# First version of a fused graph-attention layer kernel in raw Bass: layernorm, projection, masked attention over a dense adjacency, output projection and MLP, with hand-placed semaphores on five engines

A Trainium2 kernel in raw Bass, reviewed for correctness before it was run.

## The reference

~~~python
import numpy as np
import jax
import jax.numpy as jnp
def _softmax(x, axis=-1):
    return jax.nn.softmax(x, axis=axis)
def _gelu(x):
    return jax.nn.gelu(x, approximate=True)
def _silu(x):
    return jax.nn.silu(x)
def _sigmoid(x):
    return jax.nn.sigmoid(x)
def _layernorm(x, axis=-1, eps=1e-05):
    m = jnp.mean(x, axis=axis, keepdims=True)
    v = jnp.var(x, axis=axis, keepdims=True)
    return (x - m) / jnp.sqrt(v + eps)
def _scatter_add(tgt, idx, src, axis=0):
    return tgt.at[idx].add(src)
def _segment_sum(src, seg, n):
    return jax.ops.segment_sum(src, seg, n)
kernel_name = 'mk_adj_seq_d1_adj_r2_f25e41'
def setup_inputs(seed: int=0):
    np.random.seed(seed)
    _w = jnp.asarray
    def _rec_inputs():
        import jax
        import jax.numpy as jnp
        _gk = jax.random.key(seed)
        x = -0.0005207 + 1.001 * jax.random.normal(jax.random.fold_in(_gk, 1), (8192, 256), jnp.float32)
        _w = (1.0 + jnp.arange(8192, dtype=jnp.float32)) ** (-0.5)
        _w = _w / _w.mean()
        _pij = jnp.clip(0.000244141 * _w[:, None] * _w[None, :], 0.0, 1.0)
        _a = jax.random.uniform(jax.random.fold_in(_gk, 2), (8192, 8192)) < _pij
        adj = _a.astype(jnp.int32)
        return (x, adj)
    x, adj = _rec_inputs()
    def _L0_gnn_setup():
        import jax, jax.numpy as jnp
        import numpy as np
        N, DIM = (2048, 256)
        F_OUT = DIM // 8
        HID = int(DIM * 2.0)
        ALPHA = 0.2
        MASK_VAL = -9000000000000000.0
        def _layernorm(x, g, b, eps=1e-05):
            mu = x.mean(-1, keepdims=True)
            var = ((x - mu) ** 2).mean(-1, keepdims=True)
            return (x - mu) * jax.lax.rsqrt(var + eps) * g + b
        key = jax.random.key(seed)
        ks = jax.random.split(key, 8)
        x = jax.random.normal(ks[0], (N, DIM), jnp.float32)
        adj = jax.random.randint(ks[1], (N, N), 0, 2, jnp.int32)
        W = jax.random.normal(ks[2], (DIM, F_OUT), jnp.float32) * 0.1
        a = jax.random.normal(ks[3], (2 * F_OUT, 1), jnp.float32) * 0.1
        fc_w = jax.random.normal(ks[4], (DIM, F_OUT), jnp.float32) * 0.1
        fc_b = jnp.zeros((DIM,), jnp.float32)
        ln1_g = jnp.ones((DIM,), jnp.float32)
        ln1_b = jnp.zeros((DIM,), jnp.float32)
        ln2_g = jnp.ones((DIM,), jnp.float32)
        ln2_b = jnp.zeros((DIM,), jnp.float32)
        fc1_w = jax.random.normal(ks[5], (HID, DIM), jnp.float32) * 0.05
        fc1_b = jnp.zeros((HID,), jnp.float32)
        fc2_w = jax.random.normal(ks[6], (DIM, HID), jnp.float32) * 0.05
        fc2_b = jnp.zeros((DIM,), jnp.float32)
        return dict(x=x, adj=adj, W=W, a=a, fc_w=fc_w, fc_b=fc_b, ln1_g=ln1_g, ln1_b=ln1_b, ln2_g=ln2_g, ln2_b=ln2_b, fc1_w=fc1_w, fc1_b=fc1_b, fc2_w=fc2_w, fc2_b=fc2_b)
    _L0_gnn_all = _L0_gnn_setup()
    _L0_gnn_in = {k: v for k, v in _L0_gnn_all.items() if k in ('W', 'a', 'fc_w', 'fc_b', 'ln1_g', 'ln1_b', 'ln2_g', 'ln2_b', 'fc1_w', 'fc1_b', 'fc2_w', 'fc2_b')}
    del _L0_gnn_all
    return {'x': x, 'adj': adj, 'L0_gnn_W': _L0_gnn_in['W'], 'L0_gnn_a': _L0_gnn_in['a'], 'L0_gnn_fc_w': _L0_gnn_in['fc_w'], 'L0_gnn_fc_b': _L0_gnn_in['fc_b'], 'L0_gnn_ln1_g': _L0_gnn_in['ln1_g'], 'L0_gnn_ln1_b': _L0_gnn_in['ln1_b'], 'L0_gnn_ln2_g': _L0_gnn_in['ln2_g'], 'L0_gnn_ln2_b': _L0_gnn_in['ln2_b'], 'L0_gnn_fc1_w': _L0_gnn_in['fc1_w'], 'L0_gnn_fc1_b': _L0_gnn_in['fc1_b'], 'L0_gnn_fc2_w': _L0_gnn_in['fc2_w'], 'L0_gnn_fc2_b': _L0_gnn_in['fc2_b']}
def reference(x, adj, L0_gnn_W, L0_gnn_a, L0_gnn_fc_w, L0_gnn_fc_b, L0_gnn_ln1_g, L0_gnn_ln1_b, L0_gnn_ln2_g, L0_gnn_ln2_b, L0_gnn_fc1_w, L0_gnn_fc1_b, L0_gnn_fc2_w, L0_gnn_fc2_b):
    import jax
    import jax.numpy as jnp
    def _L0_gnn_ref(x, adj, W, a, fc_w, fc_b, ln1_g, ln1_b, ln2_g, ln2_b, fc1_w, fc1_b, fc2_w, fc2_b):
        import jax, jax.numpy as jnp
        import numpy as np
        N, DIM = (2048, 256)
        F_OUT = DIM // 8
        HID = int(DIM * 2.0)
        ALPHA = 0.2
        MASK_VAL = -9000000000000000.0
        def _layernorm(x, g, b, eps=1e-05):
            mu = x.mean(-1, keepdims=True)
            var = ((x - mu) ** 2).mean(-1, keepdims=True)
            return (x - mu) * jax.lax.rsqrt(var + eps) * g + b
        h = _layernorm(x, ln1_g, ln1_b)
        Wh = h @ W
        f_src = Wh @ a[:F_OUT, 0]
        f_dst = Wh @ a[F_OUT:, 0]
        e = f_src[:, None] + f_dst[None, :]
        e = jnp.where(e >= 0, e, ALPHA * e)
        att = jax.nn.softmax(jnp.where(adj > 0, e, MASK_VAL), axis=1)
        h_prime = att @ Wh
        attn_out = h_prime @ fc_w.T + fc_b
        x = x + attn_out
        h2 = _layernorm(x, ln2_g, ln2_b)
        m = jax.nn.gelu(h2 @ fc1_w.T + fc1_b, approximate=False)
        m = m @ fc2_w.T + fc2_b
        return x + m
    x = _L0_gnn_ref(x, adj, L0_gnn_W, L0_gnn_a, L0_gnn_fc_w, L0_gnn_fc_b, L0_gnn_ln1_g, L0_gnn_ln1_b, L0_gnn_ln2_g, L0_gnn_ln2_b, L0_gnn_fc1_w, L0_gnn_fc1_b, L0_gnn_fc2_w, L0_gnn_fc2_b)
    return x
_drawn_inputs = setup_inputs
def setup_inputs(seed=0):
    import zlib
    import numpy as np
    out = dict(_drawn_inputs(seed))
    spreads = {'L0_gnn_fc_b': (0.0, 0.1),
     'L0_gnn_ln1_g': (1.0, 0.2),
     'L0_gnn_ln1_b': (0.0, 0.1),
     'L0_gnn_ln2_g': (1.0, 0.2),
     'L0_gnn_ln2_b': (0.0, 0.1),
     'L0_gnn_fc1_b': (0.0, 0.1),
     'L0_gnn_fc2_b': (0.0, 0.1)}
    factors = {}
    for name, (base, spread) in spreads.items():
        noise = np.random.default_rng([zlib.crc32(name.encode()), seed]).standard_normal(out[name].shape)
        drawn = base * np.exp(spread * noise) if base else spread * noise
        out[name] = jnp.asarray(drawn.astype(out[name].dtype))
    for name, factor in factors.items():
        out[name] = (out[name] * factor).astype(out[name].dtype)
    return out
~~~

## The kernel

A first version; none has passed the check yet.

The kernel computes the whole layer in one launch. A node phase normalises x, projects it and keeps Wh and the source and target scores. An attention phase then streams the adjacency in 1024-column chunks, transposes it on TensorE, and splits it into a positive and a negative side of the leaky ReLU, so that the softmax factorises into row and column exponentials and two mask matmuls. The weighted Wh is cut into three bf16 parts to keep fp32 accuracy. The finishing work of row group g-1 (fold, divide, projection, layernorm, MLP, store) is interleaved with the units of group g.

~~~python
from contextlib import ExitStack
import concourse.bass as bass
from concourse import mybir
F32 = mybir.dt.float32
BF16 = mybir.dt.bfloat16
ALU = mybir.AluOpType
ACT = mybir.ActivationFunctionType
AX_X = mybir.AxisListType.X
RMAX = bass.bass_isa.ReduceOp.max
P = 128
ALPHA = 0.2
EPS = 1e-5
PARTS = 3
STEEP = 2.0 ** 40
def build_gat(nc, x, adj, w, w_t, a_pair, fc_t, fc_b, ln1_gb, ln2_gb, fc1_t, fc1_b, fc2_t, fc2_b, out):
    N, DIM = x.shape
    F = w.shape[1]
    FO = F + 1
    HID = fc1_t.shape[1]
    KC = DIM // P
    HC = HID // P
    JB = N // P
    ROWS = 512
    RB = ROWS // P
    GROUPS = N // ROWS
    UNIT = 4
    UNITS = JB // UNIT
    CHUNKS = UNITS // 2
    CCOLS = N // CHUNKS
    RING = 4
    AHEAD = RING - 1
    W3 = PARTS * FO
    CONSTS = 6
    CONSTS_ALL = CONSTS + PARTS + 2
    NODE_STEPS = 7
    ATT_STEPS = 8
    BAT = 16
    x_v = x.rearrange("(n p) d -> p n d", p=P)
    adj_v = adj.rearrange("(n p) j -> p n j", p=P)
    out_v = out.rearrange("(n p) d -> p n d", p=P)
    with ExitStack() as ctx:
        def sb(name, shape, dt=F32):
            return ctx.enter_context(nc.sbuf_tensor(name, shape, dt))
        def pb(name, shape, dt=F32):
            return ctx.enter_context(nc.psum_tensor(name, shape, dt))
        def sem(name):
            return ctx.enter_context(nc.semaphore(name))
        w_aug = sb("w_aug", [P, KC, F + 2])
        w_src = sb("w_src", [P, KC, P])
        w_tr = sb("w_tr", [F, DIM])
        a_sd = sb("a_sd", [F, 2])
        fc_sb = sb("fc_sb", [F, DIM])
        fcb_row = sb("fcb_row", [P, DIM])
        fc2b_row = sb("fc2b_row", [P, DIM])
        ln1 = sb("ln1", [P, 2, KC])
        ln2 = sb("ln2", [P, 2, KC])
        fc1_sb = sb("fc1_sb", [P, KC, HID])
        fc1b = sb("fc1b", [P, HC])
        fc2_sb = sb("fc2_sb", [P, HC, DIM])
        ident = sb("ident", [P, P])
        identb = sb("identb", [P, P], BF16)
        ones_n = sb("ones_n", [P, P])
        fold3 = sb("fold3", [W3, FO])
        minus_half = sb("minus_half", [P, RB])
        eps = sb("eps", [P, RB])
        wh = sb("wh", [P, JB, FO])
        sd = sb("sd", [P, 2, JB])
        s_rows = sb("s_rows", [P, N])
        steep_d = sb("steep_d", [P, JB])
        edge = sb("edge", [P, 2])
        edge_all = sb("edge_all", [P, 2])
        neg_d = sb("neg_d", [P, JB])
        d_shift = sb("d_shift", [P, JB])
        s_top = sb("s_top", [P, JB])
        s_guard = sb("s_guard", [P, JB])
        row_args = sb("row_args", [P, 2, JB])
        row_scale = sb("row_scale", [P, 2, JB])
        col_scale = sb("col_scale", [P, 2, JB])
        wh_sum = sb("wh_sum", [P, F])
        mean_row = sb("mean_row", [P, F])
        vals = [sb(f"vals{k}", [P, JB, W3], BF16) for k in range(2)]
        cut = [sb(f"cut{k}", [P, BAT, FO]) for k in range(2)]
        masks = [sb(f"masks{k}", [P, RB, CCOLS], BF16) for k in range(RING)]
        above = [sb(f"above{k}", [P, UNIT, ROWS], BF16) for k in range(2)]
        pos = [sb(f"pos{k}", [P, UNIT, ROWS], BF16) for k in range(2)]
        neg = [sb(f"neg{k}", [P, UNIT, ROWS], BF16) for k in range(2)]
        sums = sb("sums", [W3, 2, ROWS])
        scaled = [sb(f"scaled{k}", [P, RB, FO]) for k in range(2)]
        total = sb("total", [P, RB, FO])
        lonely = sb("lonely", [P, RB])
        lonely_mean = sb("lonely_mean", [P, RB, F])
        denom = sb("denom", [P, RB])
        inv_denom = sb("inv_denom", [P, RB])
        numer = sb("numer", [P, RB, F])
        att = sb("att", [P, RB, F])
        att_t = sb("att_t", [F, ROWS])
        x_in = [sb(f"x_in{k}", [P, RB, DIM]) for k in range(2)]
        x_fcb = x_in[1]
        x_mid = sb("x_mid", [P, RB, DIM])
        x_fc2b = sb("x_fc2b", [P, RB, DIM])
        h_n = sb("h_n", [P, RB, DIM])
        h_t = sb("h_t", [P, KC, ROWS])
        act_t = sb("act_t", [P, HC, ROWS])
        y_out = sb("y_out", [P, RB, DIM])
        stats = [sb(f"stats{k}", [P, RB, 6]) for k in range(2)]
        mean_var = [sb(f"mean_var{k}", [P, RB, 2]) for k in range(2)]
        var_eps = sb("var_eps", [P, RB])
        rstd = [sb(f"rstd{k}", [P, RB]) for k in range(2)]
        flipped = [pb(f"flipped{k}", [P, UNIT, ROWS], BF16) for k in range(2)]
        acc = [pb(f"acc{k}", [P, ROWS]) for k in range(2)]
        tail = [pb(f"tail{k}", [P, ROWS]) for k in range(2)]
        w_landed = sem("w_landed")
        gb_landed = sem("gb_landed")
        tail_w_landed = sem("tail_w_landed")
        x_landed = [sem(f"x_landed{k}") for k in range(2)]
        consts = sem("consts")
        wa_ready = sem("wa_ready")
        wa_saved = sem("wa_saved")
        stat_step = sem("stat_step")
        stats_done = sem("stats_done")
        rstd_step = sem("rstd_step")
        rstd_done = sem("rstd_done")
        normed = sem("normed")
        h_flipped = sem("h_flipped")
        h_t_done = sem("h_t_done")
        projected = sem("projected")
        s_saved = sem("s_saved")
        wh_saved = sem("wh_saved")
        node_step = sem("node_step")
        edges_local = sem("edges_local")
        edges_done = sem("edges_done")
        scales_ready = sem("scales_ready")
        wh_summed = sem("wh_summed")
        mean_ready = sem("mean_ready")
        mean_saved = sem("mean_saved")
        cut_step = sem("cut_step")
        vals_ready = sem("vals_ready")
        adj_landed = [sem(f"adj_landed{k}") for k in range(RING)]
        mask_ready = sem("mask_ready")
        chunk_flipped = sem("chunk_flipped")
        unit_flipped = sem("unit_flipped")
        above_ready = sem("above_ready")
        pos_ready = sem("pos_ready")
        neg_ready = sem("neg_ready")
        unit_added = sem("unit_added")
        sums_saved = sem("sums_saved")
        folded = sem("folded")
        att_step = sem("att_step")
        att_flipped = sem("att_flipped")
        att_t_ready = sem("att_t_ready")
        proj_ready = sem("proj_ready")
        x_fcb_ready = sem("x_fcb_ready")
        x_mid_ready = sem("x_mid_ready")
        stats2_step = sem("stats2_step")
        stats2_done = sem("stats2_done")
        rstd2_step = sem("rstd2_step")
        rstd2_done = sem("rstd2_done")
        x_fc2b_ready = sem("x_fc2b_ready")
        normed2 = sem("normed2")
        h2_flipped = sem("h2_flipped")
        h2_t_done = sem("h2_t_done")
        fc1_ready = sem("fc1_ready")
        gelu_done = sem("gelu_done")
        fc2_ready = sem("fc2_ready")
        y_ready = sem("y_ready")
        y_stored = sem("y_stored")
        x2_landed = sem("x2_landed")
        def over_groups(eng, body):
            body(0, first=True)
            with eng.Fori(1, GROUPS - 1) as g:
                body(g)
            body(GROUPS - 1, last=True)
        def over_pairs(eng, body):
            body(0, first=True)
            with eng.Fori(1, GROUPS // 2 - 1) as i:
                body(i)
            body(GROUPS // 2 - 1, last=True)
        block = ctx.enter_context(nc.Block())
        @block.sync
        def _(sp):
            def load_x(k, n):
                return sp.dma_start(x_in[k][:], x_v[:, bass.ds(n * RB, RB), :])
            load_x(0, 0).then_inc(x_landed[0], 16)
            sp.dma_start(w_aug[:, :, 0:F], w.rearrange("(c p) f -> p c f", p=P)).then_inc(w_landed, 16)
            sp.dma_start(w_tr[:], w_t).then_inc(w_landed, 16)
            sp.dma_start(a_sd[:], a_pair).then_inc(w_landed, 16)
            load_x(1, 1).then_inc(x_landed[1], 16)
            sp.dma_start(ln1[:], ln1_gb).then_inc(gb_landed, 16)
            sp.dma_start(ln2[:], ln2_gb).then_inc(gb_landed, 16)
            sp.dma_start(fc1b[:], fc1_b).then_inc(gb_landed, 16)
            sp.dma_start(fc_sb[:], fc_t).then_inc(tail_w_landed, 16)
            sp.dma_start(fc1_sb[:], fc1_t.rearrange("(c p) h -> p c h", p=P)).then_inc(tail_w_landed, 16)
            sp.dma_start(fc2_sb[:], fc2_t.rearrange("(c p) d -> p c d", p=P)).then_inc(tail_w_landed, 16)
            sp.dma_start(fcb_row[:], fc_b.to_broadcast([P, DIM])).then_inc(tail_w_landed, 16)
            sp.dma_start(fc2b_row[:], fc2_b.to_broadcast([P, DIM])).then_inc(tail_w_landed, 16)
            with sp.Fori(1, GROUPS // 2) as i:
                for k in range(2):
                    sp.wait_ge(normed, i * 2 + k - 1)
                    load_x(k, i * 2 + k).then_inc(x_landed[k], 16)
            def store(q, part):
                half = RB // 2
                sp.wait_ge(y_ready, q * 2 + part + 1)
                sp.dma_start(out_v[:, bass.ds(q * RB + part * half, half), :],
                             y_out[:, part * half:(part + 1) * half, :]).then_inc(y_stored, 16)
            def finish(q):
                sp.wait_ge(x_fcb_ready, q)
                load_x(0, q).then_inc(x2_landed, 16)
                store(q, 0)
                store(q, 1)
            sp.wait_ge(normed, GROUPS)
            with sp.Fori(0, GROUPS) as q:
                finish(q)
            sp.wait_ge(y_stored, 16 * 2 * GROUPS)
        @block.gpsimd
        def _(pool):
            def load_chunk(g, c):
                pool.dma_start(masks[c % RING][:], adj_v[:, bass.ds(g * RB, RB), c * CCOLS:(c + 1) * CCOLS])\
                    .then_inc(adj_landed[c % RING], 16)
            for c in range(AHEAD):
                load_chunk(0, c)
            nc.gpsimd.memset(ident[:], 0.0).then_inc(consts, 1)
            nc.gpsimd.memset(fold3[:], 0.0).then_inc(consts, 1)
            nc.gpsimd.memset(minus_half[:], -0.5).then_inc(consts, 1)
            nc.gpsimd.memset(eps[:], EPS).then_inc(consts, 1)
            nc.gpsimd.memset(wh[:], 1.0).then_inc(consts, 1)
            nc.gpsimd.memset(ones_n[:], 1.0 / N).then_inc(consts, 1)
            pool.wait_ge(consts, CONSTS)
            nc.gpsimd.affine_select(out=ident[:], in_=ident[:], compare_op=ALU.not_equal, fill=1.0,
                                    base=0, pattern=[[-1, P]], channel_multiplier=1).then_inc(consts, 1)
            for part in range(PARTS):
                nc.gpsimd.affine_select(out=fold3[:], in_=fold3[:], compare_op=ALU.not_equal, fill=1.0,
                                        base=-part * FO, pattern=[[-1, FO]], channel_multiplier=1)\
                    .then_inc(consts, 1)
                pool.wait_ge(consts, CONSTS + 2 + part)
            nc.gpsimd.tensor_copy(identb[:], ident[:]).then_inc(consts, 1)
            def inverse_deviation(step, base, mv, to, done):
                nc.gpsimd.tensor_tensor(var_eps[:], mv[:, :, 1], eps[:], ALU.add).then_inc(step, 1)
                pool.wait_ge(step, base + 1)
                nc.gpsimd.tensor_tensor(to[:], var_eps[:], minus_half[:], ALU.pow).then_inc(done, 1)
                pool.wait_ge(done, base + 1)
            with pool.Fori(0, GROUPS // 2) as i:
                for k in range(2):
                    pool.wait_ge(stats_done, i * 2 + k + 1)
                    inverse_deviation(rstd_step, i * 2 + k, mean_var[k], rstd[k], rstd_done)
            pool.wait_ge(edges_local, 2)
            nc.gpsimd.partition_all_reduce(edge_all[:], edge[:], P, RMAX).then_inc(edges_done, 1)
            pool.wait_ge(tail_w_landed, 5 * 16)
            def body(g, first=False, last=False):
                q = g - 1
                for c in range(CHUNKS):
                    if not (last and c + AHEAD >= CHUNKS):
                        if not (first and c == 0):
                            pool.wait_ge(chunk_flipped, g * CHUNKS + c)
                        ahead = c + AHEAD
                        load_chunk(g + ahead // CHUNKS, ahead % CHUNKS)
                    if not first:
                        finish_rows(q, c)
            def finish_rows(q, c):
                if c == 0:
                    pool.wait_ge(x2_landed, 16 * (q + 1))
                    pool.wait_ge(x_mid_ready, q)
                    nc.gpsimd.tensor_tensor(x_fcb[:], x_in[0][:],
                                            fcb_row[:].unsqueeze(1).to_broadcast([P, RB, DIM]),
                                            ALU.add).then_inc(x_fcb_ready, 1)
                if c == 2:
                    pool.wait_ge(stats2_done, q + 1)
                    inverse_deviation(rstd2_step, q, mean_var[0], rstd[0], rstd2_done)
                    pool.wait_ge(x_mid_ready, q + 1)
                    nc.gpsimd.tensor_tensor(x_fc2b[:], x_mid[:],
                                            fc2b_row[:].unsqueeze(1).to_broadcast([P, RB, DIM]),
                                            ALU.add).then_inc(x_fc2b_ready, 1)
            over_groups(pool, body)
            for c in range(CHUNKS):
                finish_rows(GROUPS - 1, c)
        def affine_flip(act, gb, ready):
            for c in range(KC):
                last = nc.scalar.activation(h_t[:, c, :], tail[c][:], ACT.Identity,
                                            bias=gb[:, 1, c:c + 1], scale=gb[:, 0, c:c + 1])
            last.then_inc(ready, 1)
        @block.scalar
        def _(act):
            waited = act.alloc_register("waited_act")
            act.wait_ge(gb_landed, 3 * 16)
            act.wait_ge(wa_ready, 1)
            for c in range(KC):
                nc.scalar.activation(w_aug[:, c, F:F + 2], tail[0][:, 2 * c:2 * c + 2], ACT.Copy)
                last = nc.scalar.activation(w_src[:, c, :], tail[1][:, c * P:(c + 1) * P], ACT.Copy)
            last.then_inc(wa_saved, 1)
            with act.Fori(0, GROUPS) as t:
                act.wait_ge(h_flipped, t + 1)
                affine_flip(act, ln1, h_t_done)
                act.wait_ge(projected, t + 1)
                nc.scalar.activation(s_rows[:, bass.ds(t * ROWS, ROWS)], acc[1][:], ACT.Copy)\
                    .then_inc(s_saved, 1)
            act.wait_ge(node_step, NODE_STEPS)
            nc.scalar.activation(col_scale[:, 0, :], d_shift[:], ACT.Exp)
            nc.scalar.activation(col_scale[:, 1, :], d_shift[:], ACT.Exp, scale=ALPHA)
            nc.scalar.activation(row_scale[:], row_args[:], ACT.Exp).then_inc(scales_ready, 1)
            def mark(g, u, U):
                for j in range(UNIT):
                    jb = u * UNIT + j
                    last = nc.scalar.activation(above[u % 2][:, j, :], s_rows[:, bass.ds(g * ROWS, ROWS)],
                                                ACT.Relu, bias=steep_d[:, jb:jb + 1], scale=STEEP)
                last.then_inc(above_ready, 1)
            def finish_rows(q, u):
                if u == 0:
                    act.wait_ge(unit_added, (q + 1) * UNITS)
                    act.wait_ge(folded, q)
                    for k in range(2):
                        last = nc.scalar.activation(sums[:, k, :], acc[k][0:W3, :], ACT.Copy)
                    last.then_inc(sums_saved, 1)
                if u == 3:
                    act.wait_ge(att_flipped, q + 1)
                    nc.scalar.activation(att_t[:], tail[1][0:F, :], ACT.Copy).then_inc(att_t_ready, 1)
                if u == 7:
                    act.wait_ge(h2_flipped, q + 1)
                    affine_flip(act, ln2, h2_t_done)
                if 8 <= u < 8 + HC:
                    m = u - 8
                    act.wait_ge(fc1_ready, q * HC + m + 1)
                    nc.scalar.activation(act_t[:, m, :], tail[m % 2][:], ACT.Gelu,
                                         bias=fc1b[:, m:m + 1]).then_inc(gelu_done, 1)
            def body(g, first=False, last=False):
                for u in range(UNITS):
                    if not (last and u == UNITS - 1):
                        if not (first and u == 0):
                            act.wait_ge(pos_ready, g * UNITS + u)
                            act.reg_mov(waited, 0)
                        nxt = u + 1
                        mark(g + nxt // UNITS, nxt % UNITS, None)
                    if not first:
                        finish_rows(g - 1, u)
            mark(0, 0, None)
            over_groups(act, body)
            for u in range(UNITS):
                finish_rows(GROUPS - 1, u)
        @block.tensor
        def _(pe):
            pe.wait_ge(w_landed, 3 * 16)
            for c in range(KC):
                nc.tensor.matmul(tail[0][:, 2 * c:2 * c + 2], w_tr[:, c * P:(c + 1) * P], a_sd[:],
                                 start=True, stop=True)
                last = nc.tensor.matmul(tail[1][:, c * P:(c + 1) * P], w_tr[:, c * P:(c + 1) * P],
                                        a_sd[:, 0:1].to_broadcast([F, P]), start=True, stop=True)
            last.then_inc(wa_ready, 1)
            pe.wait_ge(consts, CONSTS_ALL)
            pe.wait_ge(wa_saved, 1)
            def flip_rows(done):
                for c in range(KC):
                    for r in range(RB):
                        last = nc.tensor.transpose(tail[c][:, r * P:(r + 1) * P],
                                                   h_n[:, r, c * P:(c + 1) * P], ident[:])
                last.then_inc(done, 1)
            with pe.Fori(0, GROUPS) as t:
                pe.wait_ge(normed, t + 1)
                pe.wait_ge(h_t_done, t)
                flip_rows(h_flipped)
                pe.wait_ge(h_t_done, t + 1)
                pe.wait_ge(wh_saved, t)
                pe.wait_ge(s_saved, t)
                for r in range(RB):
                    for c in range(KC):
                        nc.tensor.matmul(acc[0][:, r * (F + 2):(r + 1) * (F + 2)],
                                         h_t[:, c, r * P:(r + 1) * P], w_aug[:, c, :],
                                         start=(c == 0), stop=(c == KC - 1))
                for c in range(KC):
                    last = nc.tensor.matmul(acc[1][:], w_src[:, c, :], h_t[:, c, :],
                                            start=(c == 0), stop=(c == KC - 1))
                last.then_inc(projected, 1)
            pe.wait_ge(wh_summed, 1)
            pe.wait_ge(h_t_done, GROUPS)
            nc.tensor.matmul(tail[0][:, 0:F], ones_n[:], wh_sum[:], start=True, stop=True).then_inc(mean_ready, 1)
            pe.wait_ge(mean_saved, 1)
            def flip(g, u):
                c = u // 2
                if u % 2 == 0:
                    pe.wait_ge(mask_ready, g * CHUNKS + c + 1)
                for j in range(UNIT):
                    col = (u % 2 * UNIT + j) * P
                    for r in range(RB):
                        last = nc.tensor.transpose(flipped[u % 2][:, j, r * P:(r + 1) * P],
                                                   masks[c % RING][:, r, col:col + P], identb[:])
                last.then_inc(unit_flipped, 1)
                if u % 2:
                    pe.wait_ge(unit_flipped, g * UNITS + u + 1)
                    pe.sem_inc(chunk_flipped, 1)
            def add(g, u):
                for k, side, ready in ((0, pos, pos_ready), (1, neg, neg_ready)):
                    pe.wait_ge(ready, g * UNITS + u + 1)
                    for j in range(UNIT):
                        jb = u * UNIT + j
                        last = nc.tensor.matmul(acc[k][0:W3, :], vals[k][:, jb, :], side[u % 2][:, j, :],
                                                start=(jb == 0), stop=(jb == JB - 1))
                last.then_inc(unit_added, 1)
            def finish_rows(q, u):
                if u == 1:
                    pe.wait_ge(sums_saved, q + 1)
                    pe.wait_ge(y_ready, 2 * q)
                    for r in range(RB):
                        for k in range(2):
                            last = nc.tensor.matmul(tail[0][:, (2 * r + k) * FO:(2 * r + k + 1) * FO],
                                                    sums[:, k, r * P:(r + 1) * P], fold3[:],
                                                    start=True, stop=True)
                    last.then_inc(folded, 1)
                if u == 3:
                    pe.wait_ge(att_step, (q + 1) * ATT_STEPS)
                    for r in range(RB):
                        last = nc.tensor.transpose(tail[1][0:F, r * P:(r + 1) * P], att[:, r, :], ident[:])
                    last.then_inc(att_flipped, 1)
                if u == 4:
                    pe.wait_ge(att_t_ready, q + 1)
                    for r in range(RB):
                        last = nc.tensor.matmul(tail[r // 2][:, r % 2 * DIM:(r % 2 + 1) * DIM],
                                                att_t[:, r * P:(r + 1) * P], fc_sb[:], start=True, stop=True)
                    last.then_inc(proj_ready, 1)
                if u == 7:
                    pe.wait_ge(normed2, q + 1)
                    flip_rows(h2_flipped)
                if 8 <= u < 8 + HC:
                    m = u - 8
                    pe.wait_ge(h2_t_done, q + 1)
                    if m >= 2:
                        pe.wait_ge(gelu_done, q * HC + m - 1)
                    for c in range(KC):
                        last = nc.tensor.matmul(tail[m % 2][:], fc1_sb[:, c, m * P:(m + 1) * P], h_t[:, c, :],
                                                start=(c == 0), stop=(c == KC - 1))
                    last.then_inc(fc1_ready, 1)
                if 12 <= u < 15:
                    pe.wait_ge(gelu_done, (q + 1) * HC)
                    for r in ((0,), (1,), (2, 3))[u - 12]:
                        for m in range(HC):
                            last = nc.tensor.matmul(tail[r // 2][:, r % 2 * DIM:(r % 2 + 1) * DIM],
                                                    act_t[:, m, r * P:(r + 1) * P], fc2_sb[:, m, :],
                                                    start=(m == 0), stop=(m == HC - 1))
                    if u > 12:
                        last.then_inc(fc2_ready, 1)
            def body(g, first=False, last=False):
                for u in range(UNITS):
                    if not (first and u < 2):
                        pe.wait_ge(neg_ready, g * UNITS + u - 1)
                    flip(g, u)
                    if u > 0:
                        if u == 1 and not first:
                            pe.wait_ge(sums_saved, g)
                        if first and (u - 1) % (BAT // UNIT) == 0:
                            pe.wait_ge(vals_ready, (u - 1) // (BAT // UNIT) + 1)
                        add(g, u - 1)
                    elif not first:
                        add(g - 1, UNITS - 1)
                    if not first:
                        finish_rows(g - 1, u)
            over_groups(pe, body)
            add(GROUPS - 1, UNITS - 1)
            pe.wait_ge(tail_w_landed, 5 * 16)
            for u in range(UNITS):
                finish_rows(GROUPS - 1, u)
        @block.vector
        def _(dve):
            waited = dve.alloc_register("waited_dve")
            dve.reg_mov(waited, 0)
            def row_stats(xt, st, mv, step, base, done):
                for r in range(RB):
                    last = nc.vector.bn_stats(st[:, r, :], xt[:, r, :])
                last.then_inc(step, 1)
                dve.wait_ge(step, base + 1)
                dve.reg_add(waited, waited, 0)
                for r in range(RB):
                    last = nc.vector.bn_aggr(mv[:, r, :], st[:, r, :])
                last.then_inc(done, 1)
            def normalise(xt, mv, rs, done):
                for r in range(RB):
                    last = nc.vector.tensor_scalar(h_n[:, r, :], xt[:, r, :], mv[:, r, 0:1], rs[:, r:r + 1],
                                                   ALU.subtract, ALU.mult)
                last.then_inc(done, 1)
            def stats_of(i, k):
                dve.wait_ge(x_landed[k], i * 16 + 16)
                row_stats(x_in[k], stats[k], mean_var[k], stat_step, i * 2 + k, stats_done)
            def save_nodes(t):
                dve.wait_ge(projected, t + 1)
                got = acc[0][:, 0:RB * (F + 2)].rearrange("p (r f) -> p r f", r=RB)
                nc.vector.tensor_copy(wh[:, bass.ds(t * RB, RB), 0:F], got[:, :, 0:F])
                nc.vector.tensor_copy(sd[:, :, bass.ds(t * RB, RB)],
                                      got[:, :, F:F + 2].rearrange("p r k -> p k r")).then_inc(wh_saved, 1)
            def pair(i, first=False, last=False):
                for k in range(2):
                    t = i * 2 + k
                    if not (last and k):
                        stats_of(i + k, 1 - k)
                    dve.wait_ge(rstd_done, t + 1)
                    dve.wait_ge(stats_done, t + 1)
                    if not (first and k == 0):
                        dve.wait_ge(h_flipped, t)
                    normalise(x_in[k], mean_var[k], rstd[k], normed)
                    if not (first and k == 0):
                        save_nodes(t - 1)
            dve.wait_ge(consts, CONSTS_ALL)
            stats_of(0, 0)
            over_pairs(dve, pair)
            save_nodes(GROUPS - 1)
            steps = [0]
            def node(ins):
                steps[0] += 1
                ins.then_inc(node_step, 1)
                dve.wait_ge(node_step, steps[0])
            dve.wait_ge(wh_saved, GROUPS)
            nc.vector.reduce_max(edge[:, 0:1], sd[:, 1, :], AX_X).then_inc(edges_local, 1)
            node(nc.vector.tensor_scalar(neg_d[:], sd[:, 1, :], -1.0, None, ALU.mult))
            nc.vector.reduce_max(edge[:, 1:2], neg_d[:], AX_X).then_inc(edges_local, 1)
            nc.vector.reduce_sum(wh_sum[:], wh[:, :, 0:F].rearrange("p n f -> p f n"), AX_X).then_inc(wh_summed, 1)
            node(nc.vector.tensor_scalar(steep_d[:], sd[:, 1, :], STEEP, None, ALU.mult))
            dve.wait_ge(edges_done, 1)
            node(nc.vector.tensor_scalar(d_shift[:], sd[:, 1, :], edge_all[:, 0:1], None, ALU.subtract))
            node(nc.vector.tensor_scalar(s_top[:], sd[:, 0, :], edge_all[:, 0:1], None, ALU.add))
            node(nc.vector.scalar_tensor_tensor(out=s_guard[:], in0=s_top[:], scalar=ALPHA, in1=s_top[:],
                                                op0=ALU.mult, op1=ALU.max))
            node(nc.vector.tensor_tensor(row_args[:, 0, :], s_top[:], s_guard[:], ALU.subtract))
            node(nc.vector.scalar_tensor_tensor(out=row_args[:, 1, :], in0=s_top[:], scalar=ALPHA,
                                                in1=s_guard[:], op0=ALU.mult, op1=ALU.subtract))
            assert steps[0] == NODE_STEPS
            dve.wait_ge(mean_ready, 1)
            nc.vector.tensor_copy(mean_row[:], tail[0][:, 0:F]).then_inc(mean_saved, 1)
            dve.wait_ge(scales_ready, 1)
            cuts = [0]
            def part(ins):
                cuts[0] += 1
                ins.then_inc(cut_step, 1)
                dve.wait_ge(cut_step, cuts[0])
            def cut_values(b):
                at = slice(b * BAT, (b + 1) * BAT)
                for k in range(2):
                    hi, mid, lo = (vals[k][:, at, n * FO:(n + 1) * FO] for n in range(PARTS))
                    part(nc.vector.tensor_tensor(cut[0][:], wh[:, at, :],
                                                 col_scale[:, k, at].unsqueeze(2).to_broadcast([P, BAT, FO]),
                                                 ALU.mult))
                    part(nc.vector.tensor_copy(hi, cut[0][:]))
                    part(nc.vector.tensor_tensor(cut[1][:], cut[0][:], hi, ALU.subtract))
                    part(nc.vector.tensor_copy(mid, cut[1][:]))
                    last = nc.vector.tensor_tensor(lo, cut[1][:], mid, ALU.subtract)
                    if k == 0:
                        part(last)
                    else:
                        last.then_inc(vals_ready, 1)
                        dve.wait_ge(vals_ready, b + 1)
            for b in range(JB // BAT):
                cut_values(b)
            def clean(g, c):
                dve.wait_ge(adj_landed[c % RING], (g * (CHUNKS // RING) + c // RING + 1) * 16)
                m = masks[c % RING]
                nc.vector.tensor_scalar(m[:], m[:], 0.0, 1.0, ALU.max, ALU.min).then_inc(mask_ready, 1)
            def finish_rows(q, u):
                if u == 2:
                    dve.wait_ge(folded, q + 1)
                    got = tail[0][:, 0:RB * 2 * FO].rearrange("p (r k f) -> p r k f", r=RB, k=2)
                    n = [0]
                    def step(ins):
                        n[0] += 1
                        ins.then_inc(att_step, 1)
                        dve.wait_ge(att_step, q * ATT_STEPS + n[0])
                    for k in range(2):
                        step(nc.vector.tensor_tensor(
                            scaled[k][:], got[:, :, k, :],
                            row_scale[:, k, bass.ds(q * RB, RB)].unsqueeze(2).to_broadcast([P, RB, FO]),
                            ALU.mult))
                    step(nc.vector.tensor_tensor(total[:], scaled[0][:], scaled[1][:], ALU.add))
                    step(nc.vector.tensor_scalar(lonely[:], total[:, :, F], 0.0, None, ALU.is_equal))
                    nc.vector.tensor_tensor(lonely_mean[:], lonely[:].unsqueeze(2).to_broadcast([P, RB, F]),
                                            mean_row[:].unsqueeze(1).to_broadcast([P, RB, F]), ALU.mult)
                    step(nc.vector.tensor_tensor(denom[:], total[:, :, F], lonely[:], ALU.add))
                    step(nc.vector.reciprocal(inv_denom[:], denom[:]))
                    step(nc.vector.tensor_tensor(numer[:], total[:, :, 0:F], lonely_mean[:], ALU.add))
                    step(nc.vector.tensor_tensor(att[:], numer[:],
                                                 inv_denom[:].unsqueeze(2).to_broadcast([P, RB, F]), ALU.mult))
                    assert n[0] == ATT_STEPS
                if u == 5:
                    dve.wait_ge(proj_ready, q + 1)
                    dve.wait_ge(x_fcb_ready, q + 1)
                    dve.wait_ge(x_fc2b_ready, q)
                    for k in range(2):
                        rows = slice(k * RB // 2, (k + 1) * RB // 2)
                        last = nc.vector.tensor_tensor(x_mid[:, rows, :],
                                                       tail[k][:].rearrange("p (r d) -> p r d", d=DIM),
                                                       x_fcb[:, rows, :], ALU.add)
                    last.then_inc(x_mid_ready, 1)
                    dve.wait_ge(x_mid_ready, q + 1)
                    row_stats(x_mid, stats[0], mean_var[0], stats2_step, q, stats2_done)
                if u == 7:
                    dve.wait_ge(rstd2_done, q + 1)
                    dve.wait_ge(stats2_done, q + 1)
                    normalise(x_mid, mean_var[0], rstd[0], normed2)
                if u in (14, 15):
                    k = u - 14
                    rows = slice(k * RB // 2, (k + 1) * RB // 2)
                    dve.wait_ge(fc2_ready, q * 2 + k + 1)
                    dve.wait_ge(x_fc2b_ready, q + 1)
                    dve.wait_ge(y_stored, q * 32)
                    nc.vector.tensor_tensor(y_out[:, rows, :], tail[k][:].rearrange("p (r d) -> p r d", d=DIM),
                                            x_fc2b[:, rows, :], ALU.add).then_inc(y_ready, 1)
            def body(g, first=False, last=False):
                for u in range(UNITS):
                    if u % 2 == 0 and not (last and u == UNITS - 2):
                        c = u // 2 + 1
                        clean(g + c // CHUNKS, c % CHUNKS)
                    if not first:
                        finish_rows(g - 1, u)
                    U = g * UNITS + u
                    dve.wait_ge(unit_flipped, U + 1)
                    dve.wait_ge(above_ready, U + 1)
                    if not (first and u < 2):
                        dve.wait_ge(unit_added, U - 1)
                    nc.vector.tensor_tensor(pos[u % 2][:], above[u % 2][:], flipped[u % 2][:], ALU.min)\
                        .then_inc(pos_ready, 1)
                    dve.wait_ge(pos_ready, U + 1)
                    nc.vector.tensor_tensor(neg[u % 2][:], flipped[u % 2][:], pos[u % 2][:], ALU.subtract)\
                        .then_inc(neg_ready, 1)
            clean(0, 0)
            over_groups(dve, body)
            for u in range(UNITS):
                finish_rows(GROUPS - 1, u)
def kernel(x, adj, L0_gnn_W, L0_gnn_a, L0_gnn_fc_w, L0_gnn_fc_b, L0_gnn_ln1_g, L0_gnn_ln1_b,
           L0_gnn_ln2_g, L0_gnn_ln2_b, L0_gnn_fc1_w, L0_gnn_fc1_b, L0_gnn_fc2_w, L0_gnn_fc2_b):
    import numpy as np
    import concourse.bacc as bacc
    from concourse.bass_utils import run_bass_kernel_spmd
    def columns(v):
        return np.asarray(v).reshape(-1, P).T
    laid = {
        "x": np.asarray(x),
        "adj": np.asarray(adj),
        "w": np.asarray(L0_gnn_W),
        "w_t": np.asarray(L0_gnn_W).T,
        "a_pair": np.asarray(L0_gnn_a).reshape(2, -1).T,
        "fc_t": np.asarray(L0_gnn_fc_w).T,
        "fc_b": np.asarray(L0_gnn_fc_b)[None, :],
        "ln1_gb": np.stack([columns(L0_gnn_ln1_g), columns(L0_gnn_ln1_b)], axis=1),
        "ln2_gb": np.stack([columns(L0_gnn_ln2_g), columns(L0_gnn_ln2_b)], axis=1),
        "fc1_t": np.asarray(L0_gnn_fc1_w).T,
        "fc1_b": columns(L0_gnn_fc1_b),
        "fc2_t": np.asarray(L0_gnn_fc2_w).T,
        "fc2_b": np.asarray(L0_gnn_fc2_b)[None, :],
    }
    nc = bacc.Bacc("TRN2", target_bir_lowering=False, num_devices=1)
    arrays, args = {}, []
    for name, v in laid.items():
        arrays[f"in_{name}"] = np.ascontiguousarray(v)
        args.append(nc.dram_tensor(f"in_{name}", v.shape, mybir.dt.from_np(v.dtype), kind="ExternalInput").ap())
    out = nc.dram_tensor("out", laid["x"].shape, F32, kind="ExternalOutput").ap()
    build_gat(nc, *args, out)
    r = run_bass_kernel_spmd(nc, [arrays], core_ids=[0])
    return r.results[0]["out"]
~~~

## The check

The check is the build for the chip, then a run in the instruction-level simulator with its race detector on. The run must end, and the outputs must be finite and agree with the reference within bounds. The ways it can end:

A. it passes
B. a data race: two accesses to the same memory (SBUF, PSUM or DRAM) that nothing orders, a PSUM bank conflict among them
C. a semaphore race: a wait that different increments can meet, or an increment or clear that is not ordered with a wait and can change what the wait sees
D. deadlock or hang: instructions wait on each other for ever, whether the build finds the cycle, the simulator stops, or the run times out
E. NaN or inf turns up in an output or on the way
F. wrong values: finite, but they differ from the reference by more than the check allows
G. a read of memory that was never written or still holds another tile's data, or an access out of bounds
H. the build refuses the kernel: no space, an operand or instruction that the hardware rules do not allow, or a check of the builder such as low-precision accumulation
I. the chip stops the program with an error

## The review, before the run

Sizes: N=8192, GROUPS=16, UNITS=16, CHUNKS=8, RING=4, JB=64, W3=99.

**Space.** SBUF adds up to roughly 193 KB per partition, below the roughly 208 KiB usable. PSUM is `flipped` 2×2 banks, `acc` 2 and `tail` 2, which is exactly eight. There are about 62 semaphores.

**Mask ring.** At global chunk step C, Pool waits `chunk_flipped >= C` and loads chunk C+3 into the slot that held C-1. PE raises `chunk_flipped` only after waiting on its own `unit_flipped`. `adj_landed` waits for (2g + c//4 + 1)*16, and each slot has one DMA in flight. Safe.

**Unit pipeline.**
- `flip` waits `neg_ready >= U-1`, so the DVE reads of unit U-2 are over.
- `mark` of unit U+1 waits `pos_ready >= U`.
- The `pos` write waits `unit_added >= U-1`, and `neg` waits for its own `pos_ready`.
- `add(g,0)` restarts `acc` only after `sums_saved >= g`.

**Tail banks.** The order is fold (after `y_ready >= 2q`), att transpose (after `att_step`), projection (after `att_t_ready`), h2 flip (after `normed2`), fc1 (`h2_t_done`, then `gelu_done >= 4q+m-1`), fc2 (`gelu_done >= 4(q+1)`). Each writer waits for the previous reader. Several start=True groups share a bank, but each finishes before the next starts, and a start clears bits, not data (the Trainium skill, "PSUM — Partial Sum Buffer").

**Counts.** `consts` reaches 6+1+3+1 = 11 = CONSTS_ALL. `node` is called 7 times and `step` 8 times. `vals_ready` batches of 16 blocks match units 4b..4b+3. `y_stored` adds 32 per group and is awaited at 32q.

**Deadlock.** Tracing u=0..15 with q=g-1 closes. Pool's wait at c=2 needs DVE u=5, which needs only chunks through 3, while chunk 5 is already requested. DVE u=7 needs `rstd2_done`, which follows from `chunk_flipped >= 8g+2`. ACT and PE then follow `normed2`.

**Reused buffers.** `x_fcb = x_in[1]` is written after `x2_landed`, which SP requests after `normed >= 16`. `x_fc2b` has no direct wait on its last reader. Pool's `x2_landed >= 16(q+1)` implies that SP passed `store(q-1, 1)` and therefore saw `y_ready >= 2q`. `x_mid` waits `x_fc2b_ready >= q`.

**Same-engine reads after writes.** DVE waits on its own semaphore between dependent steps. `lonely_mean` carries no increment, but two later awaited steps cover it. ACT never waits on `s_saved`. Rows 0..14 are covered through PE's `s_saved >= t` and then `projected`. Block 15 is covered through `above_ready`, then `pos_ready`.

**Least trusted place.** PE reads `fc_sb`, `fc1_sb` and `fc2_sb` from group 1 on, yet its `pe.wait_ge(tail_w_landed, 5 * 16)` stands after `over_groups`. The order must come from elsewhere. Pool waits for the same 80 before it loads chunk 3. PE's `flip(0, 6)` needs `mask_ready >= 4`, hence `adj_landed` of that chunk. The chain closes in group 0, if the detector carries Pool's wait through the DMA it issues.

**Layout and dtypes.** Unit u, block j is column (4u+j)*128, which matches `steep_d[:, jb]` and `vals[k][:, jb, :]`. Row order r*128+p matches `s_rows` and `out_v`. The bf16 transposes write bf16 PSUM. The int32-to-bf16 load is issued from GpSimd, where casting DMAs belong (the Trainium skill, "DMA: Bandwidth & Descriptors"). No DVE instruction takes two PSUM inputs.

**Numerics.** Exponents are shifted by the maximum target score and the leaky guard. Three bf16 parts carry about 24 bits. Mean degree is about 2, so empty rows are common. There the denominator is exactly 0, `lonely` makes it 1 and the mean of Wh is used, as a uniform softmax gives. No inf or NaN path was found.

**Residual doubt.** Builder acceptance of GpSimd `ALU.pow` on two tensors, `partition_all_reduce`, and register pressure from the many loop-dependent waits.

Chances: A 66%, B 10%, C 3%, D 5%, E 1%, F 5%, G 2%, H 7%, I 1%.

Forecast: A.

## The result

The version passed the check.

## Why

The run ended with outputs inside the bounds and no race reported. It does not show which path closed each ordering. The paths below come from the code.

**Tail weights.** PE first reads `fc_sb` in `finish_rows(0, 4)`, during group 1. Its own `pe.wait_ge(tail_w_landed, 5 * 16)` stands after `over_groups(pe, body)`.
- Pool waits for the same 80 before `over_groups(pool, body)`, and its first trip then loads chunk 3.
- DVE cleans chunk 3 after `adj_landed[3]` and raises `mask_ready` to 4.
- PE's `flip(0, 6)` waits for `mask_ready` 4, still in group 0.

If Pool's wait stood after its group loop, this path would be gone (not run).

**Mask ring.** At step C, Pool waits for `chunk_flipped` C and loads chunk C+3 into the slot of chunk C-1. PE raises that count after `pe.wait_ge(unit_flipped, g * UNITS + u + 1)`, so the transposes have finished. A wait lower by one would let the load overwrite a slot still being read (not run).

**Two-deep unit buffers.** The waits are `neg_ready` U-1 before `flip`, `pos_ready` U before marking unit U+1, and `unit_added` U-1 before writing `pos`. Each count names the last reader of the buffer with the same parity.

**Accumulators and tail banks.**
- ACT copies both `acc` banks after `unit_added` reaches 16(q+1). From group 1 on, PE restarts them only after `pe.wait_ge(sums_saved, g)`.
- `tail` passes from fold to attention transpose, projection, flip, fc1 and fc2. `att_step`, `att_t_ready`, `normed2`, `h2_t_done` and `gelu_done` each follow the previous read.
- `pe.wait_ge(y_ready, 2 * q)` guards the fold against the previous group's last two reads. It is not the sole order: before the fold PE also waits for `neg_ready` 16(q+1), and the DVE instruction that raises it to that count comes after both output adds in DVE's queue.

**Indirect reuse.**
- Pool rewrites `x_fc2b` with no direct wait on DVE's output add. Pool's `x2_landed` 16(q+1) implies that SP has passed `store(q - 1, 1)`, which waited for `y_ready` 2q.
- In the node phase, `rstd[k]` is rewritten for row group t+2 only after its statistics. These wait for a load that SP issues after `normed` t+1, when the old value has been read.

**Progress.** Pool blocks at c=2 on `stats2_done`, which DVE raises at u=5. By then Pool has requested chunk 5, and DVE has needed only chunks up to 3. DVE's u=7 wait on `rstd2_done` needs Pool to reach c=2, whose `chunk_flipped` wait needs units 2 and 3 flipped.

**Numerics.**
- All exponents are at most zero: `d_shift` subtracts the maximum target score, and `s_guard` is the larger of `s_top` and 0.2 `s_top`. The row and column factors multiply to the reference's exponential up to a row constant.
- `pos` is the mask where s+d is clearly positive, and `neg` is the rest of the mask. Near zero, both sides give nearly the same exponential.
- Column F of `wh` stays 1 from the memset and yields the denominator. For an empty row it is exactly zero, so `lonely` makes it 1 and `mean_row` gives the uniform average that the reference's softmax gives.

**Not settled.** The run gives no error margin. It also does not show whether the three-part split is needed, or whether every wait is. `neg_d`, and with it `edge_all[:, 1:2]`, feeds no later result.

## On a chip

No chip run is shown. By the skill's ScalarE page, activations are table approximations with per-function error budgets, so the margin of `Exp` and `Gelu` on silicon stays open, and by its PSUM page a bank collision there raises an error and can return wrong data. Accuracy of `ALU.pow` on GpSimd rests on nothing shown beyond this pass.

## The review in hindsight

The forecast was right. The deciding step was the one on the least trusted place. The review saw that PE's own wait on `tail_w_landed` comes too late to guard its first reads. It then looked for another order: Pool's earlier wait, the load of chunk 3, and `flip(0, 6)` needing `mask_ready >= 4`. Stopping at the misplaced wait would have pointed to B.

The reuse of `x_fc2b` was handled the same way, through SP's `store(q-1, 1)`. The deadlock trace named the points at which Pool and DVE need each other, which gave a reason for a low D.

The doubts over `ALU.pow`, `partition_all_reduce` and the loop-dependent waits were about builder acceptance. The code alone could not settle them, and the pass did. One omission is small: the review did not trace `rstd` and `mean_var`, which alternate between Pool and DVE in the node phase. Their order runs through `stats_done`, `rstd_done` and SP's loads.

## What to carry to other kernels

When a buffer has no direct wait between its last reader and its next writer, follow the other engines' waits before calling it a race; a DMA issued after a wait can carry the order. Write such a chain down with its counts, since moving one wait on another engine can cut it. For rings, express each wait as "the last reader of this slot has finished" and check it with a step number. When finishing work is interleaved with the next group, trace the unit at which each engine needs the next one.
